# A change to a kernel

A Trainium2 kernel in raw Bass. Each change is traced through the code before it is run; then its result is given, and at the end why.

## The inputs

From the reference program:

~~~python
kernel_name = 'mk_audio_tower_d1_tok_audfeat256_r4_b0be01'
~~~

The reference program's inputs, by name, type and shape:

~~~text
x: float32 [8, 750, 64]
L0_tok_W_in: float32 [2, 64, 64]
L0_tok_b_in: float32 [2, 64]
L0_tok_W_out: float32 [2, 64, 64]
L0_tok_b_out: float32 [2, 64]
L0_tok_core_diag: float32 [64]
L0_tok_conv_filter: float32 [15]
L0_attn_Wq: float32 [64, 64]
L0_attn_Wk: float32 [64, 64]
L0_attn_Wv: float32 [64, 64]
L0_attn_Wo: float32 [64, 64]
L0_ffn_gate_w: float32 [64, 16]
L0_ffn_gate_b: float32 [16]
L0_ffn_w1: float32 [16, 64, 128]
L0_ffn_b1: float32 [16, 128]
L0_ffn_w2: float32 [16, 128, 64]
L0_ffn_b2: float32 [16, 64]
L0_ffn_gamma: float32 [64]
L0_ffn_beta: float32 [64]
~~~

## The kernel

This version passes the check below. Parts that the changes do not touch are left out, as marked.

~~~python
from contextlib import ExitStack
import concourse.bass as bass
from concourse import mybir
F32 = mybir.dt.float32
F32R = mybir.dt.float32r
I32 = mybir.dt.int32
ALU = mybir.AluOpType
ACT = mybir.ActivationFunctionType
AX = mybir.AxisListType
P = 128
TOK = 125
PAIR = 2
GATE_LAG = 3
OUT_LAG = 5
REL = 5
HID = 3
EARLY = 4
CHUNKS = [0, 1, 2, 4, 6, 8, 10, 12, 14]
ROW = 768
BIG = 3.4028234663852886e38
EPS = 1e-5
class Signal:
    def __init__(self, sem, per, unit=1):
        self.sem, self.per, self.unit = sem, per, unit
    def after(self, g, k):
        return (self.per * g + k) * self.unit
def audio_tower(nc, x, w_in, b_in, w_out, b_out, core, filt, wq, wk, wv, wo,
                gate_w, gate_b, w1, b1, w2, b2, gamma, beta, out):
    B, T, D = x.shape
    TO = out.shape[1]
    E, _, F = w1.shape
    NG = B // PAIR
    NT = T // TOK
    NR = TO // TOK
    NJ = NR * PAIR
    HT = T // 2
    W = TO + 1
    TAPS = filt.shape[0]
    assert D * PAIR == P and F == P and T == 2 * TO and HT == NR * TOK
    ctx = ExitStack()
    with ctx:
        def sb(name, shape, dt=F32):
            return ctx.enter_context(nc.sbuf_tensor(name, shape, dt))
        def bank(name):
            return ctx.enter_context(nc.psum_tensor(name, [P, 512], F32))
        def sem(name):
            return ctx.enter_context(nc.semaphore(name))
        def signal(name, per=1, unit=1):
            return Signal(sem(name), per, unit)
# ... lines 50 to 57 left out
        filt_pad = nc.dram_tensor("filt_pad", [1, ROW], F32)
# ... lines 59 to 64 left out
        wo_t = sb("wo_t", [D, D])
        w_qk = sb("w_qk", [P, P])
        w_vo = sb("w_vo", [P, P])
        minus_half = sb("minus_half", [TOK, NJ])
        causal_cap = sb("causal_cap", [TOK, TOK])
        row_pos = sb("row_pos", [TOK, NR], I32)
        row_cnt = sb("row_cnt", [TOK, NR])
# ... lines 72 to 79 left out
        w1_lo = sb("w1_lo", [P, E, F], F32R)
        w2_s = sb("w2_s", [F, E, D])
        b1_s = sb("b1_s", [E, F])
        b1_col = sb("b1_col", [F, E])
        b2_s = sb("b2_s", [E, D])
        rep6 = sb("rep6", [E, NJ, E])
        own_tile = sb("own_tile", [NJ * E, NJ])
        b2_mean = sb("b2_mean", [NJ * E, 1])
        b2_cent = sb("b2_cent", [NJ * E, D])
        b2_diag = sb("b2_diag", [NJ * E, NJ, D])
        gamma_b = sb("gamma_b", [TOK, 1, D])
        beta_b = sb("beta_b", [TOK, 1, D])
        x_in = [sb(f"x_in{i}", [TOK, NT, PAIR, D]) for i in range(2)]
        buf_a = [sb(f"buf_a{i}", [P, NT * P]) for i in range(NG)]
        buf_b = [sb(f"buf_b{i}", [P, NT * P]) for i in range(NG)]
        hres = [sb(f"hres{i}", [TOK, NJ, D]) for i in range(NG)]
        xn1 = [sb(f"xn1_{i}", [TOK, NJ, D]) for i in range(NG)]
        def by_tile(buf):
            return buf[0:TOK, :].rearrange("p (c n) -> p c n", c=NT)
        xn1_t = sb("xn1_t", [P, TO])
        q_t = sb("q_t", [P, TO])
        v_s = sb("v_s", [TOK, NR, P])
        attn = sb("attn", [TOK, PAIR, NJ * TOK])
        h2 = [sb(f"h2_{i}", [TOK, NJ, D]) for i in range(3)]
        xn2 = sb("xn2", [TOK, NJ, D])
        split = sb("split", [TOK, NJ, 2, D], F32R)
        xs = [sb(f"xs{i}", [P, PAIR, W], F32R) for i in range(2)]
        logits = sb("logits", [TOK, NJ, E])
        top = sb("top", [TOK, 8, NJ])
        pick1 = sb("pick1", [TOK, NJ, E])
        pick2 = sb("pick2", [TOK, NJ, E])
        work = sb("work", [TOK, 4, NJ, E])
        gates = sb("gates", [TOK, NJ, E])
        gates_t = sb("gates_t", [NJ * E, TOK])
        y_base = [sb(f"y_base{i}", [TOK, NJ, D]) for i in range(2)]
        gates_dram = nc.dram_tensor("gates_dram", [NG, E, PAIR, TO], F32)
        gate_all = sb("gate_all", [P, E, PAIR, TO])
        hid = sb("hid", [F, HID, PAIR, TO])
        rel = sb("rel", [F, REL, PAIR, TO])
        y_t = sb("y_t", [P, TO])
        scaled = sb("scaled", [TOK, NJ, D])
        yn = sb("yn", [TOK, NJ, D])
        h2_beta = sb("h2_beta", [TOK, NJ, D])
# ... lines 123 to 127 left out
        y = [bank("y0"), bank("y1")]
        a0, a1 = bank("a0"), bank("a1")
        def banks_of(g):
            return (z[1], z[0], y, z[1])[g]
# ... lines 132 to 161 left out
        x_turned = signal("x_turned", 2)
        xt_ready = signal("xt_ready", 2)
        mm1 = signal("mm1", 2)
        tanh1 = signal("tanh1", 2)
        mm2 = signal("mm2", 2)
        tanh2 = signal("tanh2", 2)
        squared = signal("squared", 2)
        mm3 = signal("mm3", 2)
        tanh3 = signal("tanh3", 2)
        mm4 = signal("mm4", 2)
        biased4 = signal("biased4", 2)
        tanh4 = signal("tanh4", 2)
        conv_done = signal("conv_done")
        hres_ready = signal("hres_ready")
        ln_cent = {k: signal(f"ln_cent_{k}") for k in "TAF"}
        ln_sq = {k: signal(f"ln_sq_{k}") for k in "TAF"}
        ln_var = {k: signal(f"ln_var_{k}") for k in "TAF"}
        ln_rstd = {k: signal(f"ln_rstd_{k}") for k in "TAF"}
        ln_done = {k: signal(f"ln_done_{k}") for k in "TAF"}
        xn1_turned = signal("xn1_turned")
        xn1t_ready = signal("xn1t_ready")
        qv_done = signal("qv_done", 2)
        qt_ready = signal("qt_ready")
        v_ready = signal("v_ready")
        logit_done = signal("logit_done", PAIR)
        off_ready = signal("off_ready", 2 * PAIR)
        diag_ready = signal("diag_ready", NR * PAIR)
        ctx_done = signal("ctx_done")
        split_ready = signal("split_ready")
        split_turned = signal("split_turned", PAIR)
        xs_ready = signal("xs_ready", PAIR)
        gate_done = signal("gate_done")
        diff_ready = signal("diff_ready")
        exp_ready = signal("exp_ready")
        gates_made = signal("gates_made")
        gates_turned = signal("gates_turned")
        gates_t_ready = signal("gates_t_ready")
        gates_out = signal("gates_out", NR, 16)
        gate_all_ready = [signal(f"gate_all_ready{k}", 1, 16) for k in range(len(CHUNKS))]
        b2_done = signal("b2_done")
        y_base_ready = signal("y_base_ready")
        z_done = signal("z_done", PAIR * E)
        hid0_ready = signal("hid0_ready", E)
        rel_ready = signal("rel_ready", PAIR * E)
        hid1_ready = signal("hid1_ready", E)
        y_added = signal("y_added", E)
        yt_ready = signal("yt_ready")
        y_turned = signal("y_turned")
# ... lines 210 to 240 left out
        def walk(stages):
            for kind, g, s in plan:
                if kind in stages:
                    stages[kind](g, s)
        block = ctx.enter_context(nc.Block())
        halves = [slice(0, HT), slice(HT, T)]
        MID = 368
        BANDW = MID + TAPS // 2 + 2 * TOK + 1
        assert BANDW + TOK <= ROW and MID + TAPS // 2 >= 3 * TOK
        def conv_block(k):
            top_col = MID + TAPS // 2 + TOK * (k - 1)
            return band[:, top_col:top_col - 2 * TOK:-2]
        @block.sync
        def _(sp):
            def load_x(g):
                for b in range(PAIR):
                    src = x[PAIR * g + b].rearrange("(c p) d -> p c d", p=TOK)
                    sp.dma_start(x_in[g % 2][:, :, b, :], src).then_inc(x_in_ready[g], 16)
            def stage_a(g, s):
                if s == 12:
                    sp.wait_ge(gates_t_ready.sem, gates_t_ready.after(g, 1))
                    rows = gates_dram[g].rearrange("e b (r p) -> r b e p", r=NR)
                    for r in range(NR):
                        sp.dma_start(rows[r], gates_t[r * PAIR * E:(r + 1) * PAIR * E, :]).then_inc(gates_out.sem, 16)
                    sp.wait_ge(gates_out.sem, gates_out.after(g, NR))
                    for k, (e0, e1) in enumerate(zip(CHUNKS, CHUNKS[1:] + [E])):
# ... lines 267 to 270 left out
                        sp.dma_start(gate_all[:, e0:e1].rearrange("p e b t -> p (e b t)"),
                                     src.partition_broadcast(P)).then_inc(gate_all_ready[k].sem, 16)
            def stage_f(g, s):
                if s == 5:
                    sp.wait_ge(y_out_ready.sem, y_out_ready.after(g, 1))
                    view = y_out[:].rearrange("p (r b) d -> p r b d", b=PAIR)
                    for b in range(PAIR):
                        dst = out[PAIR * g + b].rearrange("(r p) d -> p r d", p=TOK)
                        sp.dma_start(dst, view[:, :, b, :]).then_inc(stored.sem, 16)
            load_x(0)
            load_x(1)
# ... lines 282 to 286 left out
            sp.dma_start(b1_s[:], b1).then_inc(ld_turn, 16)
            sp.dma_start(wq2[:], wq.unsqueeze(1).broadcast_to([D, PAIR, D])).then_inc(ld_attn, 16)
            sp.dma_start(wv2[:], wv.unsqueeze(1).broadcast_to([D, PAIR, D])).then_inc(ld_attn, 16)
            sp.dma_start(wk_s[:], wk).then_inc(ld_attn, 16)
            sp.dma_start(w2_s[:], w2.rearrange("e f h -> f e h")).then_inc(ld_w2, 16)
# ... lines 292 to 302 left out
        def _(act):
            act.wait_ge(zeroed, 1)
            for b in range(PAIR):
                act.dma_start(w_tok[b * D:(b + 1) * D, 0:2, b * D:(b + 1) * D],
                              w_in.rearrange("n d m -> d n m")).then_inc(ld_in, 16)
            for rows, v in ((vec_rows[0:2], b_in), (vec_rows[2:4], b_out), (vec_rows[4:5], core.unsqueeze(0))):
                n = v.shape[0]
                act.dma_start(rows, v.unsqueeze(1).broadcast_to([n, PAIR, D])).then_inc(ld_vec, 16)
            act.dma_start(bias_last[:], b_out[0].unsqueeze(0).partition_broadcast(TOK).broadcast_to([TOK, PAIR, D]))\
                .then_inc(ld_bias, 16)
            def square(k, g):
                act.wait_ge(ln_cent[k].sem, ln_cent[k].after(g, 1))
                act.activation(csq[k][:], cent[k][:], ACT.Square).then_inc(ln_sq[k].sem, 1)
            def setup(_, s):
                if s == 0:
                    act.wait_ge(vec_turned, 1)
                    act.copy(vec_cols[:], a1[:, 0:5]).then_inc(vec_turned, 1)
                    act.wait_ge(vec_turned, 2)
                elif s == 7:
                    act.wait_ge(ld_w1, 32)
                    act.copy(w1_hi[:], w1_raw[:]).then_inc(w1_ready, 1)
            def stage_t(g, s):
                banks, buf_a_g, buf_b_g = banks_of(g), buf_a[g], buf_b[g]
                if s in (1, 2, 3):
                    done, dst, said = {1: (mm1, buf_b_g, tanh1), 2: (mm2, buf_a_g, tanh2), 3: (mm3, buf_a_g, tanh3)}[s]
                    bias = vec_cols[:, (0, 1, 3)[s - 1]:(0, 1, 3)[s - 1] + 1]
                    for h in range(2):
                        act.wait_ge(done.sem, done.after(g, h + 1))
                        act.activation(dst[:, halves[h]], banks[h][:, 0:HT], ACT.Tanh,
                                       bias=bias).then_inc(said.sem, 1)
                elif s == 4:
                    for h in range(2):
                        cs = slice(NR * h, NR * (h + 1))
                        act.wait_ge(biased4.sem, biased4.after(g, 2))
                        act.activation(by_tile(buf_a_g)[:, cs], by_tile(buf_b_g)[:, cs],
                                       ACT.Tanh).then_inc(tanh4.sem, 1)
                elif s == 5:
                    act.wait_ge(conv_done.sem, conv_done.after(g, 1))
                    act.copy(hres[g][:].rearrange("p j d -> p (j d)"),
                             banks[0][0:TOK, 0:NJ * D]).then_inc(hres_ready.sem, 1)
                elif s == 6:
                    square("T", g)
            def stage_a(g, s):
                if s == 0:
                    act.wait_ge(xn1_turned.sem, xn1_turned.after(g, 1))
                    act.copy(xn1_t[:], a0[:, 0:TO]).then_inc(xn1t_ready.sem, 1)
                elif s == 1:
                    act.wait_ge(qv_done.sem, qv_done.after(g, 1))
                    act.copy(q_t[:], a0[:, 0:TO]).then_inc(qt_ready.sem, 1)
                    act.wait_ge(qv_done.sem, qv_done.after(g, 2))
                    act.copy(v_s[:].rearrange("p r n -> p (r n)"), a1[0:TOK, 0:NR * P]).then_inc(v_ready.sem, 1)
                elif s in (2, 3):
                    b = s - 2
                    act.wait_ge(logit_done.sem, logit_done.after(g, b + 1))
                    act.activation(attn[:, b, TOK:TO], a0[0:TOK, TOK:TO], ACT.Relu).then_inc(off_ready.sem, 1)
                    act.wait_ge(diag_ready.sem, diag_ready.after(g, NR * b + 1))
                    act.activation(attn[:, b, TO + TOK:TO + 2 * TOK], a1[0:TOK, TOK:2 * TOK],
                                   ACT.Relu).then_inc(off_ready.sem, 1)
                elif s == 5:
                    square("A", g)
                elif s == 8:
                    for b in range(PAIR):
                        act.wait_ge(split_turned.sem, split_turned.after(g, b + 1))
                        act.copy(xs[g % 2][:, b, 0:TO], (a0, a1)[b][:, 0:TO]).then_inc(xs_ready.sem, 1)
                elif s == 10:
                    act.wait_ge(diff_ready.sem, diff_ready.after(g, 1))
                    act.activation(top[:, 3, :], top[:, 2, :], ACT.Exp).then_inc(exp_ready.sem, 1)
                elif s == 12:
                    act.wait_ge(gates_turned.sem, gates_turned.after(g, 1))
                    if g:
                        act.wait_ge(gates_out.sem, gates_out.after(g - 1, NR))
                    act.copy(gates_t[:], a1[0:NJ * E, 0:TOK]).then_inc(gates_t_ready.sem, 1)
            def stage_f(g, s):
                if s == 0:
                    act.wait_ge(y_added.sem, y_added.after(g, E))
                    act.copy(y_t[:], y[g % 2][:, 0:TO]).then_inc(yt_ready.sem, 1)
                elif s == 2:
                    square("F", g)
            def expert(g, e):
                if g == 0 and e == 0:
                    act.wait_ge(turned_ready, 2)
                n = E * g + e
                for b in range(PAIR):
                    act.wait_ge(z_done.sem, z_done.after(g, PAIR * e + b + 1))
                    if n >= REL:
                        gated = (hid0_ready, hid1_ready)[b]
                        act.wait_ge(gated.sem, n - REL + 1)
                    act.activation(rel[:, n % REL, b], z[e % 2][b][:, 0:TO], ACT.Relu,
                                   bias=b1_col[:, e:e + 1]).then_inc(rel_ready.sem, 1)
            walk({"S": setup, "T": stage_t, "A": stage_a, "F": stage_f, "in": expert})
        @block.gpsimd
        def _(pool):
            made = [0]
            def chain(ins):
                made[0] += 1
                ins.then_inc(pool_chain, 1)
                pool.wait_ge(pool_chain, made[0])
            nc.gpsimd.memset(w_tok[:], 0.0).then_inc(zeroed, 1)
# ... lines 401 to 404 left out
            pool.wait_ge(zeroed, 2)
            pool.dma_start(filt_row[0:1, MID:MID + TAPS], filt.unsqueeze(0)).then_inc(ld_filt, 16)
            nc.gpsimd.memset(w_qk[:], 0.0).then_inc(zeroed, 1)
            nc.gpsimd.memset(w_vo[:], 0.0).then_inc(zeroed, 1)
            chain(nc.gpsimd.memset(causal_cap[:], BIG))
            nc.gpsimd.affine_select(out=causal_cap[:], in_=causal_cap[:], compare_op=ALU.is_ge, fill=0.0, base=0,
# ... lines 411 to 416 left out
            for buf in xs:
                nc.gpsimd.memset(buf[:, :, TO:W].bitcast(F32), 0.0).then_inc(const_pool, 1)
            pool.wait_ge(const_pool, 1)
            nc.gpsimd.tensor_copy(rep6[:], ident[0:E, 0:E].unsqueeze(1).broadcast_to([E, NJ, E])).then_inc(const_pool, 1)
            chain(nc.gpsimd.memset(centring[:], 0.0))
            for b in range(PAIR):
# ... lines 423 to 432 left out
            def setup(_, s):
                if s == 7:
                    pool.wait_ge(w1_ready, 1)
                    nc.gpsimd.tensor_tensor(w1_lo[:], w1_raw[:], w1_hi[:].bitcast(F32),
                                            ALU.subtract).then_inc(w1_ready, 1)
            def inverse_root(k, g):
                pool.wait_ge(ln_var[k].sem, ln_var[k].after(g, 1))
                nc.gpsimd.tensor_tensor(stat[k][:, 2, :], stat[k][:, 1, :], minus_half[:],
                                        ALU.pow).then_inc(ln_rstd[k].sem, 1)
            def stage_t(g, s):
                if s == 7:
                    inverse_root("T", g)
            def stage_a(g, s):
                if s == 6:
                    inverse_root("A", g)
            def stage_f(g, s):
                if s == 0:
                    if g == 0:
                        pool.wait_ge(ld_last, 32)
                    pool.wait_ge(ln_cent["A"].sem, ln_cent["A"].after(g, 1))
                    if g:
                        pool.wait_ge(y_out_ready.sem, y_out_ready.after(g - 1, 1))
                    nc.gpsimd.tensor_tensor(h2_beta[:], h2[g % 3][:], beta_b[:].broadcast_to([TOK, NJ, D]),
                                            ALU.add).then_inc(h2_beta_ready.sem, 1)
                elif s == 3:
                    inverse_root("F", g)
            def gate(g, e):
                n = E * g + e
                pool.wait_ge(rel_ready.sem, rel_ready.after(g, PAIR * e + 2))
                if e in CHUNKS:
                    k = CHUNKS.index(e)
                    pool.wait_ge(gate_all_ready[k].sem, gate_all_ready[k].after(g, 1))
                if n >= HID:
                    pool.wait_ge(y_added.sem, n - HID + 1)
                nc.gpsimd.tensor_tensor(hid[:, n % HID, 1], rel[:, n % REL, 1], gate_all[:, e, 1],
                                        ALU.mult).then_inc(hid1_ready.sem, 1)
            walk({"S": setup, "T": stage_t, "A": stage_a, "F": stage_f, "gate": gate})
        @block.vector
        def _(dve):
            class Chain:
                def __init__(self, sig):
                    self.sig, self.k, self.g = sig, 0, None
                def at(self, g):
                    if g != self.g:
                        assert self.k in (0, self.sig.per), (self.sig.sem, self.k)
                        self.g, self.k = g, 0
                    return self
                def __call__(self, ins):
                    self.k += 1
                    ins.then_inc(self.sig.sem, 1)
                    dve.wait_ge(self.sig.sem, self.sig.after(self.g, self.k))
            chains = {"T": Chain(t_chain), "A": Chain(a_chain), "F": Chain(f_chain)}
            def wide(ap, n=D):
                return ap.unsqueeze(2).broadcast_to([TOK, NJ, n])
            def center(k, g, src):
                link, st = chains[k].at(g), stat[k]
                link(nc.vector.tensor_reduce(st[:, 0, :], src[:], AX.X, ALU.add))
                nc.vector.scalar_tensor_tensor(out=cent[k][:], in0=wide(st[:, 0, :]), scalar=1.0 / D, in1=src[:],
                                               op0=ALU.mult, op1=ALU.subtract, reverse1=True)\
                    .then_inc(ln_cent[k].sem, 1)
            def variance(k, g):
                link, st = chains[k].at(g), stat[k]
                dve.wait_ge(ln_sq[k].sem, ln_sq[k].after(g, 1))
                link(nc.vector.tensor_reduce(st[:, 0, :], csq[k][:], AX.X, ALU.add))
                nc.vector.tensor_scalar(st[:, 1, :], st[:, 0, :], 1.0 / D, EPS, ALU.mult,
                                        ALU.add).then_inc(ln_var[k].sem, 1)
            def normalise(k, g, dst):
                dve.wait_ge(ln_rstd[k].sem, ln_rstd[k].after(g, 1))
                nc.vector.tensor_tensor(dst[:], cent[k][:], wide(stat[k][:, 2, :]), ALU.mult).then_inc(ln_done[k].sem, 1)
            def setup(_, s):
                if s == 8:
                    dve.wait_ge(vec_turned, 2)
                    dve.wait_ge(ld_out, 32)
                    nc.vector.scalar_tensor_tensor(out=core_abs[:], in0=vec_cols[:, 4:5], scalar=-1.0, in1=vec_cols[:, 4:5],
                                                   op0=ALU.mult, op1=ALU.max).then_inc(core_ready, 1)
                    dve.wait_ge(core_ready, 1)
                    nc.vector.tensor_scalar(w_tok[:, 3, :], w_tok[:, 3, :], core_abs[:, 0:1], None,
                                            ALU.mult).then_inc(core_ready, 1)
                elif s == 1:
                    dve.wait_ge(turned, 1)
                    nc.vector.tensor_copy(wo_t[:], a0[0:D, 0:D]).then_inc(turned_ready, 1)
                    nc.vector.tensor_copy(b1_col[:], a0[:, 128:128 + E]).then_inc(turned_ready, 1)
                elif s == 2:
                    dve.wait_ge(zeroed, 4)
                    dve.wait_ge(prod_done, 1)
                    for b in range(PAIR):
                        r = slice(b * D, (b + 1) * D)
                        nc.vector.tensor_copy(w_qk[r, r], a1[r, 0:D]).then_inc(prod_ready, 1)
                        nc.vector.tensor_copy(w_vo[r, r], a1[r, 128:128 + D]).then_inc(prod_ready, 1)
                elif s == 3:
                    dve.wait_ge(const_pool, 1)
                    nc.vector.tensor_reduce(own_tile[:], ident[0:NJ * E, 0:NJ * E].rearrange("p (j e) -> p j e", j=NJ),
                                            AX.X, ALU.add).then_inc(b2_diag_ready, 1)
                elif s == 4:
# ... lines 527 to 531 left out
                    nc.vector.scalar_tensor_tensor(out=b2_cent[:], in0=b2_mean[:].broadcast_to([NJ * E, D]),
                                                   scalar=1.0 / D, in1=rows, op0=ALU.mult, op1=ALU.subtract,
                                                   reverse1=True).then_inc(b2_diag_ready, 1)
                    dve.wait_ge(b2_diag_ready, 3)
                    nc.vector.tensor_tensor(b2_diag[:], b2_cent[:].unsqueeze(1).broadcast_to([NJ * E, NJ, D]),
# ... lines 537 to 542 left out
                elif s == 6:
                    dve.wait_ge(const_pool, 4)
                    nc.vector.tensor_scalar(row_cnt[:], row_pos[:], 1.0, None, ALU.max).then_inc(small, 1)
                    nc.vector.tensor_copy(prio[:, 0, :], prio_i[:]).then_inc(small, 1)
                    dve.wait_ge(ld_gate_b, 16)
# ... lines 548 to 554 left out
            def stage_t(g, s):
# ... lines 556 to 564 left out
                elif s == 4:
                    if g == 0:
                        dve.wait_ge(ld_bias, 16)
                    flat = bias_last[:].rearrange("p b d -> p (b d)").unsqueeze(1).broadcast_to([TOK, NR, P])
                    for h in range(2):
                        dve.wait_ge(mm4.sem, mm4.after(g, h + 1))
                        sums = banks_of(g)[h][0:TOK, 0:NR * P].rearrange("p (c n) -> p c n", c=NR)
                        nc.vector.tensor_tensor(by_tile(buf_b[g])[:, NR * h:NR * (h + 1), :], sums, flat,
                                                ALU.add).then_inc(biased4.sem, 1)
                elif s == 6:
                    dve.wait_ge(hres_ready.sem, hres_ready.after(g, 1))
                    center("T", g, hres[g])
                elif s == 7:
                    variance("T", g)
                elif s == 8:
                    normalise("T", g, xn1[g])
            def pick_a(link, values, best):
                link(nc.vector.tensor_reduce(best, values, AX.X, ALU.max))
                link(nc.vector.tensor_tensor(work[:, 0], values, wide(best, E), ALU.is_equal))
            def pick_b(link, chosen):
                link(nc.vector.tensor_tensor(work[:, 1], work[:, 0], prio[:].broadcast_to([TOK, NJ, E]), ALU.mult))
                link(nc.vector.tensor_reduce(top[:, 4, :], work[:, 1], AX.X, ALU.max))
                link(nc.vector.tensor_tensor(chosen, work[:, 1], wide(top[:, 4, :], E), ALU.is_equal))
            def stage_a(g, s):
                link = chains["A"].at(g)
                first, second = top[:, 0, :], top[:, 1, :]
                if s in (2, 3):
                    b = s - 2
                    dve.wait_ge(logit_done.sem, logit_done.after(g, b + 1))
                    for o, src in ((TO, a1[0:TOK, 0:TOK]), (0, a0[0:TOK, 0:TOK]),
                                   (TO + 2 * TOK, a0[0:TOK, TO:TO + TOK])):
                        if o == 0:
                            dve.wait_ge(off_ready.sem, off_ready.after(g, 2 * b + 1))
                        nc.vector.scalar_tensor_tensor(out=attn[:, b, o:o + TOK], in0=src, scalar=0.0,
                                                       in1=causal_cap[:], op0=ALU.max,
                                                       op1=ALU.min).then_inc(diag_ready.sem, 1)
                elif s == 4:
                    dve.wait_ge(ctx_done.sem, ctx_done.after(g, 1))
                    for r in range(NR):
                        js = slice(PAIR * r, PAIR * (r + 1))
                        ins = nc.vector.scalar_tensor_tensor(
                            out=h2[g % 3][:, js, :].rearrange("p j d -> p (j d)"), in0=a0[0:TOK, r * P:(r + 1) * P],
                            scalar=row_inv[:, r:r + 1], in1=hres[g][:, js, :].rearrange("p j d -> p (j d)"),
                            op0=ALU.mult, op1=ALU.add)
                    link(ins)
                elif s == 5:
                    center("A", g, h2[g % 3])
                elif s == 6:
                    variance("A", g)
                elif s == 7:
                    normalise("A", g, xn2)
                    dve.wait_ge(ln_done["A"].sem, ln_done["A"].after(g, 1))
                    link(nc.vector.tensor_copy(split[:, :, 0, :], xn2[:]))
                    nc.vector.tensor_tensor(split[:, :, 1, :], xn2[:], split[:, :, 0, :].bitcast(F32),
                                            ALU.subtract).then_inc(split_ready.sem, 1)
                elif s == 9:
                    dve.wait_ge(gate_done.sem, gate_done.after(g, 1))
                    sums = a0[0:TOK, 0:NJ * 2 * E].rearrange("p (j s e) -> p j s e", s=2, e=E)
                    link(nc.vector.tensor_tensor(work[:, 3], sums[:, :, 1, :], gate_bb[:].broadcast_to([TOK, NJ, E]), ALU.add))
                    link(nc.vector.tensor_tensor(logits[:], sums[:, :, 0, :], work[:, 3], ALU.add))
                    pick_a(link, logits[:], first)
                    pick_b(link, pick1[:])
                elif s == 10:
                    link(nc.vector.scalar_tensor_tensor(out=work[:, 2], in0=pick1[:], scalar=-BIG, in1=logits[:],
                                                        op0=ALU.mult, op1=ALU.add))
                    pick_a(link, work[:, 2], second)
                    nc.vector.tensor_tensor(top[:, 2, :], second, first, ALU.subtract).then_inc(diff_ready.sem, 1)
# ... lines 632 to 640 left out
                elif s == 13:
                    dve.wait_ge(b2_done.sem, b2_done.after(g, 1))
                    nc.vector.tensor_tensor(y_base[g % 2][:].rearrange("p j d -> p (j d)"), a0[0:TOK, 0:NJ * D],
                                            xn2[:].rearrange("p j d -> p (j d)"), ALU.add).then_inc(y_base_ready.sem, 1)
            def stage_f(g, s):
                link = chains["F"].at(g)
                if s == 2:
                    dve.wait_ge(y_turned.sem, y_turned.after(g, 1))
# ... lines 649 to 653 left out
                elif s == 4:
                    if g == 0:
                        dve.wait_ge(ld_last, 32)
                    dve.wait_ge(ln_cent["F"].sem, ln_cent["F"].after(g, 1))
                    link(nc.vector.tensor_tensor(scaled[:], cent["F"][:], gamma_b[:].broadcast_to([TOK, NJ, D]), ALU.mult))
                    dve.wait_ge(ln_rstd["F"].sem, ln_rstd["F"].after(g, 1))
                    link(nc.vector.tensor_tensor(yn[:], scaled[:], wide(stat["F"][:, 2, :]), ALU.mult))
# ... lines 661 to 664 left out
            def gate(g, e):
                n = E * g + e
                dve.wait_ge(rel_ready.sem, rel_ready.after(g, PAIR * e + 1))
                if e in CHUNKS:
                    k = CHUNKS.index(e)
                    dve.wait_ge(gate_all_ready[k].sem, gate_all_ready[k].after(g, 1))
                if n >= HID:
                    dve.wait_ge(y_added.sem, n - HID + 1)
                nc.vector.tensor_tensor(hid[:, n % HID, 0], rel[:, n % REL, 0], gate_all[:, e, 0],
                                        ALU.mult).then_inc(hid0_ready.sem, 1)
            walk({"S": setup, "T": stage_t, "A": stage_a, "F": stage_f, "gate": gate})
        @block.tensor
        def _(pe):
            mm = nc.tensor.matmul
            pe.wait_ge(const_pool, 1)
            def setup(_, s):
# ... lines 681 to 684 left out
                elif s == 1:
                    pe.wait_ge(ld_turn, 32)
                    nc.tensor.transpose(a0[0:D, 0:D], wo_s[:], ident[0:D, 0:D])
                    nc.tensor.transpose(a0[:, 128:128 + E], b1_s[:], ident[0:E, 0:E]).then_inc(turned, 1)
                elif s == 2:
                    pe.wait_ge(turned_ready, 2)
# ... lines 691 to 693 left out
                    mm(a1[:, 128:128 + D], wv2[:].rearrange("p b d -> p (b d)"), wo_t[:],
                       start=True, stop=True).then_inc(prod_done, 1)
                elif s == 4:
                    pe.wait_ge(ld_b2, 16)
                    pe.wait_ge(const_pool, 8)
                    mm(a0[0:NJ * E, 256:256 + D], rep6[:].rearrange("p j e -> p (j e)"), b2_s[:],
                       start=True, stop=True).then_inc(b2_rows, 1)
            def stage_t(g, s):
                banks = banks_of(g)
                if s == 0:
# ... lines 704 to 706 left out
                    for c in range(NT):
                        ins = nc.tensor.transpose(banks[c // NR][:, c % NR * TOK:(c % NR + 1) * TOK],
                                                  x_in[g % 2][:, c].rearrange("p b d -> p (b d)"), ident[0:TOK, 0:TOK])
                        if c % NR == NR - 1:
                            ins.then_inc(x_turned.sem, 1)
                elif s in (1, 2, 3):
                    if g == 0 and s == 1:
                        pe.wait_ge(ld_in, 32)
                    if g == 0 and s == 3:
                        pe.wait_ge(core_ready, 2)
                    src, ready, said = {1: (buf_a, xt_ready, mm1), 2: (buf_b, tanh1, mm2), 3: (buf_b, squared, mm3)}[s]
                    for h in range(2):
                        pe.wait_ge(ready.sem, ready.after(g, h + 1))
                        mm(banks[h][:, 0:HT], w_tok[:, (0, 1, 3)[s - 1], :], src[g][:, halves[h]],
                           start=True, stop=True).then_inc(said.sem, 1)
                elif s == 4:
                    for c in range(NT):
                        if c % NR == 0:
                            pe.wait_ge(tanh3.sem, tanh3.after(g, c // NR + 1))
                        ins = mm(banks[c // NR][0:TOK, c % NR * P:(c % NR + 1) * P],
                                 buf_a[g][:, c * TOK:(c + 1) * TOK], w_tok[:, 2, :], start=True, stop=True)
                        if c % NR == NR - 1:
                            ins.then_inc(mm4.sem, 1)
                elif s == 5:
                    if g == 0:
                        pe.wait_ge(conv_w_ready, 4)
                    pe.wait_ge(tanh4.sem, tanh4.after(g, 2))
                    for r in range(NR):
                        cs = [c for c in range(2 * r - 1, 2 * r + 3) if 0 <= c < NT]
                        for c in cs:
                            ins = mm(banks[0][0:TOK, r * P:(r + 1) * P], conv_w[:, c - 2 * r + 1, :],
                                     by_tile(buf_a[g])[:, c, :], start=c == cs[0], stop=c == cs[-1])
                    ins.then_inc(conv_done.sem, 1)
            def stage_a(g, s):
                if s == 0:
                    pe.wait_ge(ln_done["T"].sem, ln_done["T"].after(g, 1))
                    if g:
                        pe.wait_ge(y_base_ready.sem, y_base_ready.after(g - 1, 1))
                    else:
                        pe.wait_ge(b2_diag_ready, 4)
                    for r in range(NR):
                        ins = nc.tensor.transpose(a0[:, r * TOK:(r + 1) * TOK],
                                                  xn1[g][:, PAIR * r:PAIR * (r + 1)].rearrange("p b d -> p (b d)"),
                                                  ident[0:TOK, 0:TOK])
                    ins.then_inc(xn1_turned.sem, 1)
                elif s == 1:
                    if g == 0:
                        pe.wait_ge(prod_ready, 2 * PAIR)
                    pe.wait_ge(xn1t_ready.sem, xn1t_ready.after(g, 1))
                    mm(a0[:, 0:TO], w_qk[:], xn1_t[:], start=True, stop=True).then_inc(qv_done.sem, 1)
                    if g:
                        pe.wait_ge(gates_t_ready.sem, gates_t_ready.after(g - 1, 1))
                    for r in range(NR):
                        ins = mm(a1[0:TOK, r * P:(r + 1) * P], xn1_t[:, r * TOK:(r + 1) * TOK], w_vo[:],
                                 start=True, stop=True)
                    ins.then_inc(qv_done.sem, 1)
                elif s in (2, 3):
                    b = s - 2
                    if b == 0:
                        pe.wait_ge(qt_ready.sem, qt_ready.after(g, 1))
                        pe.wait_ge(v_ready.sem, v_ready.after(g, 1))
                    else:
                        pe.wait_ge(off_ready.sem, off_ready.after(g, 2))
                        pe.wait_ge(diag_ready.sem, diag_ready.after(g, NR))
                    f = slice(b * D, (b + 1) * D)
                    for m, dst in ((0, a0[0:TOK, 0:TO]), (1, a1[0:TOK, 0:2 * TOK]), (2, a0[0:TOK, TO:TO + TOK])):
                        ins = mm(dst, xn1_t[f, m * TOK:(m + 1) * TOK], q_t[f, m * TOK:TO], start=True, stop=True)
                    ins.then_inc(logit_done.sem, 1)
                elif s == 4:
                    pe.wait_ge(off_ready.sem, off_ready.after(g, 2 * PAIR))
                    pe.wait_ge(diag_ready.sem, diag_ready.after(g, NR * PAIR))
                    at = [0, TO, TO + 2 * TOK]
                    for r in range(NR):
                        for b in range(PAIR):
                            for m in range(r + 1):
                                ins = mm(a0[0:TOK, r * P + b * D:r * P + (b + 1) * D],
                                         attn[:, b, at[m] + (r - m) * TOK:at[m] + (r - m + 1) * TOK],
                                         v_s[:, m, b * D:(b + 1) * D], start=m == 0, stop=m == r)
                    ins.then_inc(ctx_done.sem, 1)
                elif s == 8:
                    pe.wait_ge(split_ready.sem, split_ready.after(g, 1))
                    for b in range(PAIR):
                        for r in range(NR):
                            ins = nc.tensor.transpose(
                                (a0, a1)[b][:, r * TOK:(r + 1) * TOK],
                                split[:, PAIR * r + b].rearrange("p s d -> p (s d)").bitcast(F32),
                                ident[0:TOK, 0:TOK])
                        ins.then_inc(split_turned.sem, 1)
                elif s == 9:
                    if g == 0:
                        pe.wait_ge(small, 5)
                    pe.wait_ge(xs_ready.sem, xs_ready.after(g, PAIR))
                    for j in range(NJ):
                        r, b = j // PAIR, j % PAIR
                        ins = mm(a0[0:TOK, j * 2 * E:(j + 1) * 2 * E], xs[g % 2][:, b, r * TOK:(r + 1) * TOK],
                                 gate_s[:].rearrange("p s e -> p (s e)"), start=True, stop=True)
                    ins.then_inc(gate_done.sem, 1)
                elif s == 12:
                    pe.wait_ge(gates_made.sem, gates_made.after(g, 1))
                    nc.tensor.transpose(a1[0:NJ * E, 0:TOK], gates[:].rearrange("p j e -> p (j e)"),
                                        ident[0:TOK, 0:TOK]).then_inc(gates_turned.sem, 1)
                elif s == 13:
                    pe.wait_ge(gates_t_ready.sem, gates_t_ready.after(g, 1))
                    mm(a0[0:TOK, 0:NJ * D], gates_t[:], b2_diag[:].rearrange("p j d -> p (j d)"),
                       start=True, stop=True).then_inc(b2_done.sem, 1)
            def stage_f(g, s):
                if s == 1:
                    if g == 0:
                        pe.wait_ge(centring_ready, 1)
                    pe.wait_ge(yt_ready.sem, yt_ready.after(g, 1))
                    for r in range(NR):
                        ins = mm(y[g % 2][0:TOK, r * P:(r + 1) * P], y_t[:, r * TOK:(r + 1) * TOK], centring[:],
                                 start=True, stop=True)
                    ins.then_inc(y_turned.sem, 1)
            def expert_in(g, e):
                if e == 0:
# ... lines 823 to 828 left out
                for b in range(PAIR):
                    if g or e >= 2:
                        pe.wait_ge(rel_ready.sem, rel_ready.after(g, PAIR * (e - 2) + b + 1))
                    mm(z[e % 2][b][:, 0:W], w1_hi[:, e, :], xs[g % 2][:, b, :], start=True, stop=False)
                    mm(z[e % 2][b][:, 0:W], w1_lo[:, e, :], xs[g % 2][:, b, :], start=False, stop=True).then_inc(z_done.sem, 1)
            def expert_out(g, e):
                pe.wait_ge(hid0_ready.sem, hid0_ready.after(g, e + 1))
                pe.wait_ge(hid1_ready.sem, hid1_ready.after(g, e + 1))
                if g == 0 and e == 0:
                    pe.wait_ge(ld_w2, 16)
                if g >= 2 and e == 0:
                    pe.wait_ge(ln_cent["F"].sem, ln_cent["F"].after(g - 2, 1))
                for b in range(PAIR):
                    ins = mm(y[g % 2][b * D:(b + 1) * D, 0:TO], w2_s[:, e, :], hid[:, (E * g + e) % HID, b],
                             start=e == 0, stop=e == E - 1)
                ins.then_inc(y_added.sem, 1)
            walk({"S": setup, "T": stage_t, "A": stage_a, "F": stage_f, "in": expert_in, "out": expert_out})
_INS = ["x", "L0_tok_W_in", "L0_tok_b_in", "L0_tok_W_out", "L0_tok_b_out", "L0_tok_core_diag", "L0_tok_conv_filter",
        "L0_attn_Wq", "L0_attn_Wk", "L0_attn_Wv", "L0_attn_Wo", "L0_ffn_gate_w", "L0_ffn_gate_b", "L0_ffn_w1",
        "L0_ffn_b1", "L0_ffn_w2", "L0_ffn_b2", "L0_ffn_gamma", "L0_ffn_beta"]
_OUT = ((8, 375, 64), "float32")
def kernel(**inputs):
# ... lines 851 to 856 left out
    for name in _INS:
        a = _np.ascontiguousarray(inputs[name])
        arrays[f"in_{name}_dram"] = a
        args.append(nc.dram_tensor(f"in_{name}_dram", a.shape, _mybir.dt.from_np(a.dtype), kind="ExternalInput").ap())
    args.append(nc.dram_tensor("out_dram", _OUT[0], _mybir.dt.from_np(_np.dtype(_OUT[1])), kind="ExternalOutput").ap())
# ... lines 862 to 865 left out
~~~

## The check

Each version is built for the chip and then run in the instruction-level simulator with its race detector on. The run must end, and the outputs must be finite and agree with the reference within bounds. A version can fail by a data race, a semaphore race, a deadlock, NaN or inf, wrong values, a read of memory that it has not written, or a refusal by the build. The simulator fills memory that was never written with NaN and refuses most reads of bytes that still belong to an earlier tile.

## Change 1, to the kernel above

~~~diff
--- before.py
+++ after.py
@@ -98,7 +98,7 @@
             return buf[0:TOK, :].rearrange("p (c n) -> p c n", c=NT)
         xn1_t = sb("xn1_t", [P, TO])
         q_t = sb("q_t", [P, TO])
-        v_s = sb("v_s", [TOK, NR, P])
+        u_t = sb("u_t", [P, TO])
         attn = sb("attn", [TOK, PAIR, NJ * TOK])
         h2 = [sb(f"h2_{i}", [TOK, NJ, D]) for i in range(3)]
         xn2 = sb("xn2", [TOK, NJ, D])
@@ -180,12 +180,13 @@
         ln_done = {k: signal(f"ln_done_{k}") for k in "TAF"}
         xn1_turned = signal("xn1_turned")
         xn1t_ready = signal("xn1t_ready")
-        qv_done = signal("qv_done", 2)
+        q_done = signal("q_done")
         qt_ready = signal("qt_ready")
-        v_ready = signal("v_ready")
-        logit_done = signal("logit_done", PAIR)
+        u_done = signal("u_done")
+        u_ready = signal("u_ready")
+        logit_done = signal("logit_done", 2)
         off_ready = signal("off_ready", 2 * PAIR)
-        diag_ready = signal("diag_ready", NR * PAIR)
+        diag_ready = signal("diag_ready", 2 * PAIR)
         ctx_done = signal("ctx_done")
         split_ready = signal("split_ready")
         split_turned = signal("split_turned", PAIR)
@@ -347,17 +348,21 @@
                     act.wait_ge(xn1_turned.sem, xn1_turned.after(g, 1))
                     act.copy(xn1_t[:], a0[:, 0:TO]).then_inc(xn1t_ready.sem, 1)
                 elif s == 1:
-                    act.wait_ge(qv_done.sem, qv_done.after(g, 1))
+                    act.wait_ge(q_done.sem, q_done.after(g, 1))
                     act.copy(q_t[:], a0[:, 0:TO]).then_inc(qt_ready.sem, 1)
-                    act.wait_ge(qv_done.sem, qv_done.after(g, 2))
-                    act.copy(v_s[:].rearrange("p r n -> p (r n)"), a1[0:TOK, 0:NR * P]).then_inc(v_ready.sem, 1)
                 elif s in (2, 3):
-                    b = s - 2
-                    act.wait_ge(logit_done.sem, logit_done.after(g, b + 1))
-                    act.activation(attn[:, b, TOK:TO], a0[0:TOK, TOK:TO], ACT.Relu).then_inc(off_ready.sem, 1)
-                    act.wait_ge(diag_ready.sem, diag_ready.after(g, NR * b + 1))
-                    act.activation(attn[:, b, TO + TOK:TO + 2 * TOK], a1[0:TOK, TOK:2 * TOK],
-                                   ACT.Relu).then_inc(off_ready.sem, 1)
+                    k = s - 2
+                    act.wait_ge(logit_done.sem, logit_done.after(g, k + 1))
+                    off = (slice(TOK, TO), slice(TOK, 2 * TOK))[k]
+                    at = (0, TO)[k]
+                    for b in range(PAIR):
+                        if b:
+                            act.wait_ge(diag_ready.sem, diag_ready.after(g, PAIR * k + 1))
+                        act.activation(attn[:, b, at + off.start:at + off.stop], (a0, a1)[b][0:TOK, off],
+                                       ACT.Relu).then_inc(off_ready.sem, 1)
+                elif s == 4:
+                    act.wait_ge(u_done.sem, u_done.after(g, 1))
+                    act.copy(u_t[:], a0[:, 0:TO]).then_inc(u_ready.sem, 1)
                 elif s == 5:
                     square("A", g)
                 elif s == 8:
@@ -589,25 +594,28 @@
                 link = chains["A"].at(g)
                 first, second = top[:, 0, :], top[:, 1, :]
                 if s in (2, 3):
-                    b = s - 2
-                    dve.wait_ge(logit_done.sem, logit_done.after(g, b + 1))
-                    for o, src in ((TO, a1[0:TOK, 0:TOK]), (0, a0[0:TOK, 0:TOK]),
-                                   (TO + 2 * TOK, a0[0:TOK, TO:TO + TOK])):
-                        if o == 0:
-                            dve.wait_ge(off_ready.sem, off_ready.after(g, 2 * b + 1))
-                        nc.vector.scalar_tensor_tensor(out=attn[:, b, o:o + TOK], in0=src, scalar=0.0,
-                                                       in1=causal_cap[:], op0=ALU.max,
+                    k = s - 2
+                    dve.wait_ge(logit_done.sem, logit_done.after(g, k + 1))
+                    for b in (1, 0):
+                        if b == 0:
+                            dve.wait_ge(off_ready.sem, off_ready.after(g, PAIR * k + 1))
+                        if k == 0:
+                            dst, src, cap = attn[:, b, 0:TOK], (a0, a1)[b][0:TOK, 0:TOK], causal_cap[:]
+                        else:
+                            dst = attn[:, b, TO:NJ * TOK].rearrange("p (c n) -> p c n", n=TOK)[:, 0:NR:2]
+                            src = (a0, a1)[b][0:TOK, 0:4 * TOK].rearrange("p (c n) -> p c n", n=TOK)[:, 0:4:3]
+                            cap = causal_cap[:].unsqueeze(1).broadcast_to([TOK, 2, TOK])
+                        nc.vector.scalar_tensor_tensor(out=dst, in0=src, scalar=0.0, in1=cap, op0=ALU.max,
                                                        op1=ALU.min).then_inc(diag_ready.sem, 1)
-                elif s == 4:
+                elif s == 5:
                     dve.wait_ge(ctx_done.sem, ctx_done.after(g, 1))
                     for r in range(NR):
                         js = slice(PAIR * r, PAIR * (r + 1))
                         ins = nc.vector.scalar_tensor_tensor(
-                            out=h2[g % 3][:, js, :].rearrange("p j d -> p (j d)"), in0=a0[0:TOK, r * P:(r + 1) * P],
+                            out=h2[g % 3][:, js, :].rearrange("p j d -> p (j d)"), in0=a1[0:TOK, r * P:(r + 1) * P],
                             scalar=row_inv[:, r:r + 1], in1=hres[g][:, js, :].rearrange("p j d -> p (j d)"),
                             op0=ALU.mult, op1=ALU.add)
                     link(ins)
-                elif s == 5:
                     center("A", g, h2[g % 3])
                 elif s == 6:
                     variance("A", g)
@@ -753,35 +761,35 @@
                     if g == 0:
                         pe.wait_ge(prod_ready, 2 * PAIR)
                     pe.wait_ge(xn1t_ready.sem, xn1t_ready.after(g, 1))
-                    mm(a0[:, 0:TO], w_qk[:], xn1_t[:], start=True, stop=True).then_inc(qv_done.sem, 1)
-                    if g:
-                        pe.wait_ge(gates_t_ready.sem, gates_t_ready.after(g - 1, 1))
-                    for r in range(NR):
-                        ins = mm(a1[0:TOK, r * P:(r + 1) * P], xn1_t[:, r * TOK:(r + 1) * TOK], w_vo[:],
-                                 start=True, stop=True)
-                    ins.then_inc(qv_done.sem, 1)
+                    mm(a0[:, 0:TO], w_qk[:], xn1_t[:], start=True, stop=True).then_inc(q_done.sem, 1)
                 elif s in (2, 3):
-                    b = s - 2
-                    if b == 0:
+                    if s == 2:
                         pe.wait_ge(qt_ready.sem, qt_ready.after(g, 1))
-                        pe.wait_ge(v_ready.sem, v_ready.after(g, 1))
-                    else:
-                        pe.wait_ge(off_ready.sem, off_ready.after(g, 2))
-                        pe.wait_ge(diag_ready.sem, diag_ready.after(g, NR))
-                    f = slice(b * D, (b + 1) * D)
-                    for m, dst in ((0, a0[0:TOK, 0:TO]), (1, a1[0:TOK, 0:2 * TOK]), (2, a0[0:TOK, TO:TO + TOK])):
-                        ins = mm(dst, xn1_t[f, m * TOK:(m + 1) * TOK], q_t[f, m * TOK:TO], start=True, stop=True)
+                        if g:
+                            pe.wait_ge(gates_t_ready.sem, gates_t_ready.after(g - 1, 1))
+                    for m, at in (((0, 0),), ((2, TO), (1, 0)))[s - 2]:
+                        if m == 1:
+                            pe.wait_ge(off_ready.sem, off_ready.after(g, PAIR))
+                            pe.wait_ge(diag_ready.sem, diag_ready.after(g, PAIR))
+                        for b in range(PAIR):
+                            f = slice(b * D, (b + 1) * D)
+                            ins = mm((a0, a1)[b][0:TOK, at:at + (NR - m) * TOK], xn1_t[f, m * TOK:(m + 1) * TOK],
+                                     q_t[f, m * TOK:TO], start=True, stop=True)
                     ins.then_inc(logit_done.sem, 1)
                 elif s == 4:
                     pe.wait_ge(off_ready.sem, off_ready.after(g, 2 * PAIR))
-                    pe.wait_ge(diag_ready.sem, diag_ready.after(g, NR * PAIR))
+                    pe.wait_ge(diag_ready.sem, diag_ready.after(g, 2 * PAIR))
                     at = [0, TO, TO + 2 * TOK]
+                    for m in range(NR):
+                        for b in range(PAIR):
+                            ins = mm(a0[b * D:(b + 1) * D, m * TOK:TO], xn1[g][:, PAIR * m + b, :],
+                                     attn[:, b, at[m]:at[m] + (NR - m) * TOK], start=m == 0, stop=m == NR - 1)
+                    ins.then_inc(u_done.sem, 1)
+                elif s == 5:
+                    pe.wait_ge(u_ready.sem, u_ready.after(g, 1))
                     for r in range(NR):
-                        for b in range(PAIR):
-                            for m in range(r + 1):
-                                ins = mm(a0[0:TOK, r * P + b * D:r * P + (b + 1) * D],
-                                         attn[:, b, at[m] + (r - m) * TOK:at[m] + (r - m + 1) * TOK],
-                                         v_s[:, m, b * D:(b + 1) * D], start=m == 0, stop=m == r)
+                        ins = mm(a1[0:TOK, r * P:(r + 1) * P], u_t[:, r * TOK:(r + 1) * TOK], w_vo[:],
+                                 start=True, stop=True)
                     ins.then_inc(ctx_done.sem, 1)
                 elif s == 8:
                     pe.wait_ge(split_ready.sem, split_ready.after(g, 1))
~~~

### Trace

1. The diff, hunk by hunk.
- Hunk 1: `v_s` [TOK, NR, P] is replaced by `u_t` [P, TO].
- Hunk 2: `qv_done`, `v_ready` go; `q_done`, `u_done`, `u_ready` come; `logit_done` per 2; `diag_ready` per 2·PAIR = 4.
- Hunk 3 (ACT): s=1 copies only `q_t`; s=2,3 Relu from a0 (b=0) and a1 (b=1); new s=4 copies a0 to `u_t`.
- Hunk 4 (DVE): diagonal blocks per batch, strided at k=1; the `h2` update moves from s=4 to s=5 and reads a1.
- Hunk 5 (PE): V matmuls leave s=1; logits are grouped by m, with batch b in bank (a0, a1)[b]; s=4 forms u in a0; new s=5 forms u·`w_vo` in a1.

2. Numbers. D=64, TO=375, T=750, NR=3, NJ=6, NG=4, TOK=125. `attn` has 750 columns per batch, `at = [0, 375, 625]`. The SBUF of the swapped tensor goes from 1536 to 1500 bytes per partition, which is a small fall. The builder of `plan` (lines 210 to 240) and the semaphores at 132 to 161 are left out. Three signals replace two, so there is one more semaphore.

3. Do stages s=4 and s=5 of "A" reach the new branches? PE and DVE had s==4, and ACT and DVE had s==5, so `plan` holds both. Every engine walks the same `plan`, so the ACT s=4 and PE s=5 branches are visited.

4. Semaphore counts per group. `logit_done`: one at s=2, one at s=3, total 2. `off_ready`: 2 Relus × 2 stages = 4 = 2·PAIR. `diag_ready`: `for b in (1, 0)` × 2 = 4. The `a_chain` count keeps one `link(ins)` for the h2 update, only moved, so `Chain.at` sees the same total. Waits for g=0: ACT on diag 1, 3; DVE on off 1, 3; PE on off/diag 2, then 4. For g=3 add 12: 13, 15, 14, 16. Each semaphore has one incrementing engine, and the Trainium skill, "PSUM — Partial Sum Buffer", gives ScalarE and VectorE strict FIFO queues and says matmuls complete in program order. Each value names one producer.

5. Can the waits close a cycle? At k=0 ACT b=0 needs only `logit_done`; DVE b=1 likewise. ACT b=1 waits diag 1 (DVE b=1); DVE b=0 waits off 1 (ACT b=0). Then PE s=4 → `u_done` → ACT s=4 → `u_ready` → PE s=5 → `ctx_done` → DVE s=5 → `ln_cent` → ACT `square("A")`. All edges point to the same or an earlier plan entry, with no loop inside an entry.

6. ACT against DVE in one bank. ACT reads a0 while DVE reads a1; each swaps only after the other's increment. They never share a bank, at k=0 or k=1.

7. PE s=2. b=0 writes a0[0:125, 0:375] after `qt_ready`, which covers the ACT read of a0. b=1 writes a1[0:125, 0:375]; its last reader was `act.copy(gates_t[:], a1...)` of g−1, covered by the moved `gates_t_ready.after(g - 1, 1)`. For g=0 the setup reads of a1 are covered by `prod_ready` at s=1. The two batches use row tiles 0:64 and 64:128 and go to different banks.

8. PE s=3. The tuple is `((2, TO), (1, 0))`. The wait stands under `if m == 1:`, so m=2 issues first with no wait. It writes (a0, a1)[b][0:125, 375:500], behind the s=2 matmuls on PE. The s=2 matmul for b=1 increments `logit_done` to 2g+1, which releases ACT reading a0[0:125, 125:375] and DVE reading a1[0:125, 0:125]. Is anything ordering the m=2 writes against these reads? PE has waited on neither `off_ready` 4g+1.. nor `diag_ready` 4g+1.. at that point, and of PE's increments ACT and DVE at k=0 wait only for `logit_done` 2g+1, which does not cover m=2. The columns are disjoint (375:500 against 0:375), but the bank and partitions 0:125 are the same. The Trainium skill, "PSUM — Partial Sum Buffer", states that two engines on one bank × quadrant collide even at disjoint columns, and that PSUM must be guarded by bank and not by address. The removed `else:` block held `off_ready.after(g, 2)` and `diag_ready.after(g, NR)` before any matmul of s=3. Plan entries of other kinds may stand between s=2 and s=3 and are not printed; in the printed lines no wait orders this pair. For g=0 this is a PE write into a0 and a1 unordered with ACT and DVE reads of the same banks.

9. The rest of s=3. m=1 writes [0:125, 0:250] after off 2 and diag 2, so all four k=0 reads are finished. `start=True` clears bits only, so the m=2 data at 375:500 survives. ACT k=1 reads 125:250 into `attn` 500:625. DVE `src` takes chunks 0 and 3 of 0:500, columns 0:125 and 375:500, both written; `dst` takes chunks 0 and 2 of 375:750, columns 375:500 and 625:750. With k=0 writing 0:125 and 125:375, all 750 columns are filled before s=4. One PSUM input per DVE instruction.

10. PE s=4. It waits off 4 and diag 4. lhsT `xn1[g][:, 2m+b, :]` is [125, 64]; rhs widths are 375, 250, 125, matching a0 columns 0:375, 125:375, 250:375. Two groups are open in a0, on partitions 0:64 and 64:128, which are different quadrants, so the second `start` leaves the first group's bits. `xn1[g]` was awaited by `ln_done["T"]` at s=0. The sum is u[d,t] = Σ xn1[key,d]·attn[key,t]; (attn·xn1)·W equals attn·(xn1·W), and `w_vo` is block diagonal.

11. s=4 copy and s=5. `u_t` is written whole by ACT after `u_done`; its earlier PE readers of g−1 precede `u_done` in matmul order. PE s=5 writes a1[0:125, 0:384] after `u_ready`, with a1's readers covered by off/diag 4. DVE reads a1 after `ctx_done`. PE s=8 rewrites a0 and a1 after `split_ready`, which follows the linked h2 update and, through `ctx_done`, the ACT copy. These accesses are ordered.

12. Weighing. Counts, shapes, coverage of `attn` and the algebra hold, and no cycle appears. The one open fault is step 8: the m=2 matmuls write banks a0 and a1 with no wait while ACT and DVE read those banks. It should be met in the first group as a PSUM bank conflict. The forecast is a data race; a pass needs an unprinted plan entry to order the pair or a check that goes only by bytes.

Verdict before the run: it fails with a data race (chance of passing: 30 in 100).

### Result

The version failed with a data race.

~~~text
PsumBankConflict: PSUM bank conflict (core 0): DVE READ(a1) and the earlier PE WRITE(a1) both use PSUM bank 7, partitions 0-31, and nothing orders them: the earlier instruction is PE instruction #90 and engine DVE is only synchronized with PE instructions through #86.
Prior Instruction I-1908 :  PE Matmult out=[dt.float32@a1_set+375:[[512, 125], [1, 125]]] in=[dt.float32@q_t_set+24250:[[375, 64], [1, 125]], dt.float32@xn1_t_set+24250:[[375, 64], [1, 125]]] start_tensor_calc=True stop_tensor_calc=True tile_size=(64, 128) tile_position=(64, 0) 
Current Instruction I-1172 : DVE TensorScalarPtr wait:S[logit_done]>=1 out=[dt.float32@attn_set+750:[[1500, 125], [1, 125]]] in=[dt.float32@a1_set:[[512, 125], [1, 125]], 0, dt.float32@causal_cap_set:[[125, 125], [1, 125]]] op0=AluOpType.max reverse0=False op1=AluOpType.min reverse1=False apply_transpose=False is_tensor_scalar_addr=False is_scalar_tensor_tensor=True is_tensor_tensor_scan=False negate_second_output=False  update:S[diag_ready]++1
~~~

## Trying a fix

Step 8 found it. PE #90 is its m=2 matmul for b=1 (`a1_set+375`, `tile_position=(64, 0)`); the DVE read of `a1` waits only for `logit_done` 1, hence PE through #86. A repair can put both PAIR waits before m=2, covering both banks.

~~~diff
--- before.py
+++ after.py
@@ -769,5 +769,5 @@
                             pe.wait_ge(gates_t_ready.sem, gates_t_ready.after(g - 1, 1))
                     for m, at in (((0, 0),), ((2, TO), (1, 0)))[s - 2]:
-                        if m == 1:
+                        if m == 2:
                             pe.wait_ge(off_ready.sem, off_ready.after(g, PAIR))
                             pe.wait_ge(diag_ready.sem, diag_ready.after(g, PAIR))
~~~

At s=3 m=2 comes first, so the two waits now precede all four matmuls, and the k=0 reads of both banks are finished by then. Those reads need only `logit_done` from s=2 and each other's first increment, so no cycle arises. No count or size changes. The u path and the strided DVE operand have not run yet; by the code both hold, which leaves a modest risk. Chance of passing: 88 in 100.

The patched version passed the check.

The run confirms that the waits placed before m=2 clear the reported conflict and that nothing behind it fails; the patched version was not run on a chip. The patch cures the fault. It gives up the overlap of the m=2 matmuls with the k=0 reads, which the change's order of m=2 before m=1 allowed. The new u path and the strided operand passed only together with the rest, so neither is proven alone.

## Why change 1 failed

The rule is in the Trainium skill, "PSUM — Partial Sum Buffer": two engines that access one bank × quadrant at the same time collide even at disjoint columns, so PSUM is guarded by bank × quadrant, or more simply by bank. Before the change, the `else:` branch waited on `off_ready.after(g, 2)` and `diag_ready.after(g, NR)` ahead of every s=3 matmul. By that page an overlap on a chip raises `PSUM_COLLISION` and mostly gives the reader wrong data (not run on a chip).

The trace in hindsight. Step 8 decided it and named the reported pair, and its value "`logit_done` to 2g+1" matches the printed wait ≥ 1 for g=0.

Steps 3 and 8 rested on the left-out `plan`. The result settles both doubts of step 12: no unprinted entry orders the pair, and the check goes by bank, not by bytes. The twin pair of step 8, ACT reading a0 against the b=0 write, is not reported; the same two waits order it. The pass of the patched version, which differs only in the condition over those waits, agrees with steps 4 to 7 and 9 to 11 in the simulator.

To carry over. When a change moves a matmul ahead of the waits that protect a PSUM bank because its columns look free, check that every ScalarE or VectorE read or write of that bank × quadrant is ordered with it. Disjoint columns do not separate two engines.
